# A change to a kernel

A Trainium2 kernel in Tile. Each change is traced through the code before it is run; then its result is given, and at the end why.

## The inputs

The reference program's inputs, by name, type and shape:

~~~text
L0_attn_hidden_states: float32 [8, 256, 256]
L0_attn_Wq: float32 [256, 256]
L0_attn_Wk: float32 [64, 256]
L0_attn_Wv: float32 [64, 256]
L0_attn_Wo: float32 [256, 256]
L0_ffn_gate_w: float32 [16, 256]
L0_ffn_expert_bias: float32 [16]
L0_ffn_w1: float32 [16, 256, 176]
L0_ffn_w2: float32 [16, 176, 256]
L0_ffn_w3: float32 [16, 256, 176]
L0_ffn_sw1: float32 [256, 352]
L0_ffn_sw2: float32 [352, 256]
L0_ffn_sw3: float32 [256, 352]
L0_c: float32 [8, 256]
L0_wmod: float32 [256, 1536]
~~~

## The kernel

This version passes the check below. Parts that the changes do not touch are left out, as marked.

~~~python
import math
from contextlib import ExitStack
import concourse.bass as bass
import concourse.tile as tile
from concourse import mybir
from concourse.masks import make_identity
from concourse._compat import with_exitstack
F32 = mybir.dt.float32
BF16 = mybir.dt.bfloat16
I32 = mybir.dt.int32
U32 = mybir.dt.uint32
AF = mybir.ActivationFunctionType
ALU = mybir.AluOpType
AX = mybir.AxisListType
PSUM = bass.MemoryType.PSUM
P = 128
B, S, HID = 8, 256, 256
NT = S // P
NK = HID // P
H, KV, D = 8, 2, 32
REP = H // KV
NH = H + 2 * KV
SW = 64
SCALAR = 256.0
QK_EPS = 1e-6
LN_EPS = 1e-5
SOFTCAP = 30.0
SIG_MIN = -87.0
E, INTER, NSH = 16, 176, 2
TOPK, G, TOPK_G = 4, 4, 2
EG = E // G
NE = E + NSH
NTOK = B * S
CAP = NTOK
MAXT = TOPK * NTOK // P + E - 1
W13 = 2 * INTER
HALF = INTER // 2
Q0 = P + SW
LIVE = P + Q0
HIDDEN = -16.0
ROW = HID + 2 * E
EARLY = 4
SH = NSH * INTER
SHC = [(c, min(P, SH - c)) for c in range(0, SH, P)]
WITHIN = "counts of tokens bound it: see MAXT and CAP"
ENG = mybir.EngineType
NOWHERE = float(1 << 20)
GROUPS = ((0, 1), (2, 3), (4, 5), (6,), (7,))
ORDERED = {ENG.PE, ENG.DVE, ENG.Activation}
BEHIND = mybir.DependencyInfo(mybir.DependencyClass.NoSync, mybir.DependencyReason.DATA)
# ... lines 51 to 69 left out
):
    nc = tc.nc
    const = ctx.enter_context(tc.tile_pool(name="const", bufs=1))
    keep = ctx.enter_context(tc.tile_pool(name="keep", bufs=B))
    mctx = ctx.enter_context(ExitStack())
    mp = mctx.enter_context(tc.tile_pool(name="modw", bufs=1, side="right"))
    c_sb = const.tile([B, HID], F32)
    nc.sync.dma_start(out=c_sb, in_=c_in)
    wmod_sb = mp.tile([P, NK, 6 * HID], F32)
    wmod_v = wmod.rearrange("(k p) n -> p k n", p=P)
    def load_mod(n):
        nc.sync.dma_start(
            out=wmod_sb[:, :, n * 512 : (n + 1) * 512], in_=wmod_v[:, :, n * 512 : (n + 1) * 512]
        )
    load_mod(0)
    xs = []
    for b in range(B):
        xs.append(keep.tile([P, NT, HID], F32, tag="x", name=f"x_{b}"))
    def load_x(b):
        nc.sync.dma_start(out=xs[b], in_=x_in[b].rearrange("(t p) d -> p t d", p=P))
    load_x(0)
    wqkv_sb = const.tile([P, NK, NH * D], F32)
    nc.sync.dma_start(out=wqkv_sb, in_=wqkvT.rearrange("(k p) n -> p k n", p=P))
    rope_sb = const.tile([P, NT, 2, D], F32)
    nc.sync.dma_start(out=rope_sb, in_=rope.rearrange("(t p) a d -> p t a d", p=P))
    load_x(1)
    for n in (1, 2):
        load_mod(n)
    wo_sb = const.tile([P, NK, HID], F32)
    nc.sync.dma_start(out=wo_sb, in_=woT.rearrange("(k p) n -> p k n", p=P))
    gw_sb = const.tile([P, NK, E], F32)
    nc.sync.dma_start(out=gw_sb, in_=gate_wT.rearrange("(k p) n -> p k n", p=P))
    bias_sb = const.tile([P, E], F32)
    nc.sync.dma_start(
        out=bias_sb,
        in_=expert_bias.rearrange("(o e) -> o e", o=1).to_broadcast([P, E]),
    )
    for b in range(2, B):
        load_x(b)
    ident = const.tile([P, P], F32)
    make_identity(nc, ident)
    nhalf = const.tile([P, NT * NH], F32)
    nc.gpsimd.memset(nhalf, -0.5)
    identb = const.tile([P, P], BF16)
    nc.gpsimd.tensor_copy(identb, ident)
    maskb = const.tile([P, LIVE], BF16)
    nc.gpsimd.memset(maskb, 0.0)
    for lo, n in ((0, P), (P, Q0)):
        nc.gpsimd.affine_select(
            out=maskb[:, lo : lo + n], in_=maskb[:, lo : lo + n], compare_op=ALU.is_ge, fill=HIDDEN,
            base=0, pattern=[[1, n]], channel_multiplier=-1,
        )
        nc.gpsimd.affine_select(
            out=maskb[:, lo : lo + n], in_=maskb[:, lo : lo + n], compare_op=ALU.is_ge, fill=HIDDEN,
            base=SW - 1, pattern=[[-1, n]], channel_multiplier=1,
        )
    pmask = const.tile([P, P], F32)
    nc.gpsimd.memset(pmask, -1.0)
    nc.scalar.activation(pmask, pmask, AF.Exp, scale=SOFTCAP)
    NPROB = 3
    probs = [const.tile([P, 2, P + S], F32, name=f"probs_{i}") for i in range(NPROB)]
    for pr in probs:
        nc.gpsimd.tensor_copy(
            pr[:, :, LIVE : P + S], pmask[:, 0 : S - Q0].unsqueeze(1).to_broadcast([P, 2, S - Q0])
        )
    lowG = const.tile([P, G, G], F32)
    nc.gpsimd.memset(lowG, 1.0)
    nc.gpsimd.affine_select(
        out=lowG, in_=lowG, compare_op=ALU.is_gt, fill=0.0,
        base=0, pattern=[[1, G], [-1, G]], channel_multiplier=0,
    )
    before = const.tile([P, P], F32)
    nc.gpsimd.memset(before, 1.0)
    nc.gpsimd.affine_select(
        out=before, in_=before, compare_op=ALU.is_gt, fill=0.0,
        base=0, pattern=[[1, P]], channel_multiplier=-1,
    )
    ones = const.tile([P, P], F32)
    nc.gpsimd.memset(ones, 1.0)
    mps_ctx = ctx.enter_context(ExitStack())
    mps = mps_ctx.enter_context(tc.tile_pool(name="modps", bufs=2, space=PSUM))
    st = const.tile([P, B, NT, 6], F32)
    mv = const.tile([P, B, NT, 2], F32)
    rs = const.tile([P, B, NT], F32)
    nmr = const.tile([P, B, NT], F32)
    def stats(b0, b1):
        for b in range(b0, b1):
            for t in range(NT):
                nc.vector.bn_stats(st[:, b, t, :], xs[b][:, t, :])
                nc.vector.bn_aggr(mv[:, b, t, :], st[:, b, t, :])
        nc.vector.tensor_scalar(rs[:, b0:b1], mv[:, b0:b1, :, 1], LN_EPS, None, ALU.add)
        n = (b1 - b0) * NT
        nc.gpsimd.tensor_tensor(
            rs[:, b0:b1], rs[:, b0:b1], nhalf[:, 0:n].rearrange("p (b t) -> p b t", t=NT), ALU.pow
        )
        nc.vector.scalar_tensor_tensor(
            nmr[:, b0:b1], mv[:, b0:b1, :, 0], -1.0, rs[:, b0:b1], ALU.mult, ALU.mult
        )
    gates = mp.tile([B, 2, HID], F32)
    modT = const.tile([P, 4, NK, B], F32)
    mod_sb = mp.tile([B, 6, HID], F32)
    pt = mps.tile([P, NK, B], F32, tag="pt", name="cT_ps")
    for k in range(NK):
        nc.tensor.transpose(pt[:, k, :], c_sb[:, k * P : (k + 1) * P], ident[:B, :B])
    cT = mp.tile([P, NK, B], F32)
    nc.vector.tensor_copy(cT, pt)
    sig = mp.tile([P, NK, B], F32)
    nc.vector.tensor_scalar(sig, cT, SIG_MIN, None, ALU.max)
    nc.scalar.activation(sig, sig, AF.Exp, scale=-1.0)
    nc.vector.tensor_scalar(sig, sig, 1.0, None, ALU.add)
    nc.vector.reciprocal(sig, sig)
    scT = mp.tile([P, NK, B], F32)
    nc.vector.tensor_tensor(scT, cT, sig, ALU.mult)
    stats(0, 1)
    mod_flat = mod_sb.rearrange("p a d -> p (a d)")
    def modulation(n):
        pm = mps.tile([B, 512], F32, tag="pm", name=f"mod_ps_{n}")
        for k in range(NK):
            nc.tensor.matmul(
                out=pm,
                lhsT=scT[:, k, :],
                rhs=wmod_sb[:, k, n * 512 : (n + 1) * 512],
                start=(k == 0),
                stop=(k == NK - 1),
            )
        nc.scalar.copy(mod_flat[:, n * 512 : (n + 1) * 512], pm)
    def columns(i, a):
        nc.vector.tensor_scalar(mod_sb[:, a + 1, :], mod_sb[:, a + 1, :], 1.0, None, ALU.add)
        pt2 = mps.tile([P, 2, NK, B], F32, tag="pt", name=f"modT_ps_{i}")
        for j in range(2):
            for k in range(NK):
                nc.tensor.transpose(
                    pt2[:, j, k, :], mod_sb[:, a + j, k * P : (k + 1) * P], ident[:B, :B]
                )
        nc.vector.tensor_copy(modT[:, i : i + 2], pt2)
    modulation(0)
    columns(0, 0)
    wv = wqkv_sb[:, :, (H + KV) * D :].rearrange("p k (h d) -> p k h d", d=D)
    wvm = mp.tile([P, NK, KV], F32)
    nc.vector.tensor_reduce(wvm, wv, AX.X, ALU.add)
    nc.vector.scalar_tensor_tensor(
        wv, wvm.unsqueeze(3).to_broadcast([P, NK, KV, D]), -1.0 / D, wv, ALU.mult, ALU.add
    )
    stats(1, 2)
    modulation(1)
    modulation(2)
    columns(2, 3)
    for i, a in enumerate((2, 5)):
        g = mod_sb[:, a, :]
        sgn = mp.tile([B, HID], F32, tag="sgn", name=f"sgn_{i}")
        nc.vector.tensor_scalar(sgn, g, 0.0, 2.0, ALU.is_ge, ALU.mult)
        mag = mp.tile([B, HID], F32, tag="mag", name=f"mag_{i}")
        nc.vector.scalar_tensor_tensor(mag, g, -1.0, g, ALU.mult, ALU.max)
        nc.vector.tensor_scalar(mag, mag, 0.25, None, ALU.max)
        nc.vector.scalar_tensor_tensor(gates[:, i, :], sgn, -1.0, mag, ALU.add, ALU.mult)
    gates_d = tc.dram_tile([2, B, HID], F32, name="gates_d")
    nc.sync.dma_start(out=gates_d.rearrange("a b d -> b a d"), in_=gates)
    def apart(ins, group):
        i = ins.ins if hasattr(ins, "ins") else ins
        if group in written:
            tc.declare_no_dep(i, group=group, reason="rows of their own")
        written.add(group)
        tc.add_to_no_dep_group(group, i)
    written = set()
    NB = NTOK // P
    acc = const.tile([P, E], F32)
    nc.vector.memset(acc, 0.0)
    first = const.tile([P, E], F32)
    nc.gpsimd.iota(
        first, pattern=[[CAP, E]], base=1, channel_multiplier=0,
        allow_small_or_imprecise_dtypes=True,
    )
    home = const.tile([P, NB], F32)
    for g in GROUPS:
        nc.gpsimd.iota(
            home[:, g[0] * NT : (g[-1] + 1) * NT], pattern=[[P - TOPK * NTOK, len(g) * NT]],
            base=g[0] * S - NTOK, channel_multiplier=1, allow_small_or_imprecise_dtypes=True,
        )
    tno = const.tile([E, MAXT], F32)
# ... lines 249 to 252 left out
    eno = const.tile([P, E], F32)
# ... lines 254 to 257 left out
    start = const.tile([E, 1], F32)
# ... lines 259 to 262 left out
    upto = const.tile([E, E], F32)
    nc.gpsimd.memset(upto, 1.0)
    nc.gpsimd.affine_select(
        out=upto, in_=upto, compare_op=ALU.is_ge, fill=0.0,
        base=0, pattern=[[1, E]], channel_multiplier=-1,
    )
    rows_d = tc.dram_tile([E * CAP + P, ROW], F32, name="rows_d")
    none = const.tile([P, ROW], F32)
    nc.gpsimd.memset(none[:, 0 : HID + E], 0.0)
    nc.gpsimd.memset(none[:, HID + E : ROW], NOWHERE)
    yt = tc.dram_tile([(TOPK * NTOK + MAXT * P), HID], F32, name="yt")
    apart_to = const.tile([P, MAXT], F32)
    nc.gpsimd.iota(
        apart_to, pattern=[[P, MAXT]], base=TOPK * NTOK, channel_multiplier=1,
        allow_small_or_imprecise_dtypes=True,
    )
    pno = const.tile([P, 1], F32)
    nc.gpsimd.iota(
        pno, pattern=[[0, 1]], base=0, channel_multiplier=1, allow_small_or_imprecise_dtypes=True,
    )
    mctx.close()
    mps_ctx.close()
    w13 = const.tile([P, NK, E, W13], F32)
    w2_sb = const.tile([HALF, 2, E, HID], F32)
    sw13_sb = const.tile([P, NK, 2, SH], F32)
    sw2_sb = const.tile([P, len(SHC), HID], F32)
    h2T = const.tile([P, NK, B, S], F32)
    def clear_rows():
        nc.sync.dma_start(
            out=rows_d[0 : E * CAP, :].rearrange("(e p) w -> p e w", e=E)[0:P],
            in_=none.unsqueeze(1).to_broadcast([P, E, ROW]),
        )
        nc.sync.dma_start(out=rows_d[E * CAP :, :], in_=none)
    def load_experts():
        for half, w in enumerate((sw1, sw3)):
            nc.sync.dma_start(
                out=sw13_sb[:, :, half, :], in_=w.rearrange("(k p) h -> p k h", p=P)
            )
        for i, (c, n) in enumerate(SHC):
            nc.sync.dma_start(out=sw2_sb[:n, i, :], in_=sw2[c : c + n, :])
        for e0 in range(0, E, EG):
            for half, w in enumerate((w1, w3)):
                for k in range(NK):
                    nc.sync.dma_start(
                        out=w13[:, k, e0 : e0 + EG, half * INTER : (half + 1) * INTER],
                        in_=w[e0 : e0 + EG, k * P : (k + 1) * P, :].rearrange("e p h -> p e h"),
                    )
        for i in range(2):
            nc.sync.dma_start(
                out=w2_sb[:, i], in_=w2[:, i * HALF : (i + 1) * HALF, :].rearrange("e p d -> p e d")
            )
    with ExitStack() as actx:
        actx.enter_context(tc.manual_schedule(engines=ORDERED))
        wk = actx.enter_context(tc.tile_pool(name="wk", bufs=2))
        ps_m = actx.enter_context(tc.tile_pool(name="ps_m", bufs=2, space=PSUM))
        ps_s = actx.enter_context(tc.tile_pool(name="ps_s", bufs=2, space=PSUM))
        ps_o = actx.enter_context(tc.tile_pool(name="ps_o", bufs=2, space=PSUM))
        def misc(name):
            return ps_m.tile([P, 512], F32, tag="mm", name=name)
        def transposed(src, name):
            pt = misc(f"pt_{name}").rearrange("p (k s) -> p k s", k=NK)
            for k in range(NK):
                for t in range(NT):
                    nc.tensor.transpose(
                        pt[:, k, t * P : (t + 1) * P], src[:, t, k * P : (k + 1) * P], ident
                    )
            return pt
        def modulate(dst, pt, i, b):
            for k in range(NK):
                nc.scalar.activation(
                    dst[:, k], pt[:, k], AF.Identity,
                    bias=modT[:, i, k, b : b + 1], scale=modT[:, i + 1, k, b : b + 1],
                )
        x1n, hTs, rs_q, qkvs, units, turned, pvs, ats, aTs, pws, x2n, pts, lgs, gas, hids, sqs, pays = (
            {} for _ in range(17)
        )
        puts = []
        powers = []
        def power(out, in_):
            powers.append(nc.gpsimd.tensor_tensor(out, in_, nhalf[:, 0 : in_.shape[-1]], ALU.pow))
        def put_some(n):
            for _ in range(min(n, len(puts))):
                put = puts.pop(0)()
                tc.add_manual_dep(
                    getattr(put, "ins", put), getattr(powers[-1], "ins", powers[-1]).name, BEHIND,
                    reason="powers first",
                )
        def norm_stage(b):
            xn = wk.tile([P, NT, HID], F32, tag="xn", name=f"xn_{b}")
            for t in range(NT):
                nc.scalar.activation(
                    xn[:, t, :], xs[b][:, t, :], AF.Identity,
                    bias=nmr[:, b, t : t + 1], scale=rs[:, b, t : t + 1],
                )
            x1n[b] = xn
        def turn_norm_stage(b):
            pt = transposed(x1n.pop(b), f"a{b}")
            hT = wk.tile([P, NK, S], F32, tag="hT", name=f"hT_{b}", bufs=1)
            modulate(hT, pt, 0, b)
            hTs[b] = hT
            ga = wk.tile([P, HID], F32, tag="ga", name=f"ga_{b}", bufs=3)
            nc.sync.dma_start(out=ga, in_=gates_d[0, b : b + 1, :].to_broadcast([P, HID]))
            gas[b] = ga
        def qkv_stage(b, t):
            hd = D // 2
            if t == 0:
                r = wk.tile([P, NT, H + KV, D], F32, tag="r", name=f"r_{b}", bufs=3)
                v = wk.tile([P, NT, KV, D], F32, tag="v", name=f"v_{b}", bufs=3)
                rs_q[b] = (r, v)
            r, v = rs_q[b]
            hT = hTs[b]
            pq = misc(f"pq_{b}_{t}")
            for k in range(NK):
                nc.tensor.matmul(
                    out=pq[:, 0 : NH * D],
                    lhsT=hT[:, k, t * P : (t + 1) * P],
                    rhs=wqkv_sb[:, k, :],
                    start=(k == 0),
                    stop=(k == NK - 1),
                )
            pqh = pq[:, 0 : NH * D].rearrange("p (h d) -> p h d", d=D)
            qk = pqh[:, 0 : H + KV, :]
            shape = [P, H + KV, D]
            nc.vector.tensor_tensor(
                r[:, t], qk, rope_sb[:, t, 0, :].unsqueeze(1).to_broadcast(shape), ALU.mult
            )
            rot = wk.tile([P, H + KV, D], F32, tag="rot", name=f"rot_{b}_{t}", bufs=1)
            for lo, hi in ((0, hd), (hd, 0)):
                nc.vector.tensor_tensor(
                    rot[:, :, lo : lo + hd], qk[:, :, hi : hi + hd],
                    rope_sb[:, t, 1, lo : lo + hd].unsqueeze(1).to_broadcast([P, H + KV, hd]),
                    ALU.mult,
                )
            nc.scalar.copy(v[:, t], pqh[:, H + KV : NH, :])
            nc.vector.tensor_tensor(r[:, t], r[:, t], rot, ALU.add)
        def centre_stage(b):
            r, v = rs_q[b]
            n = NT * (H + KV)
            rf = r.rearrange("p t h d -> p (t h) d")
            mean = wk.tile([P, n], F32, tag="mean", name=f"mean_{b}")
            nc.vector.tensor_reduce(mean, rf, AX.X, ALU.add)
            nc.vector.scalar_tensor_tensor(
                rf, mean.unsqueeze(2).to_broadcast([P, n, D]), -1.0 / D, rf, ALU.mult, ALU.add
            )
            m = NT * NH
            sq = wk.tile([P, m, D], F32, tag="sq", name=f"sq_{b}", bufs=1)
            nc.scalar.activation(sq[:, n:m, :], v.rearrange("p t h d -> p (t h) d"), AF.Square)
            nc.scalar.activation(sq[:, 0:n, :], rf, AF.Square)
            sqs[b] = sq
        def unit_stage(b):
            r, v = rs_q[b]
            sq = sqs.pop(b)
            rstd = wk.tile([P, NT * NH], F32, tag="rstd", name=f"rstd_{b}", bufs=3)
            nc.vector.tensor_reduce(rstd, sq, AX.X, ALU.add)
            nc.vector.tensor_scalar(rstd, rstd, D * QK_EPS, None, ALU.add)
            power(rstd, rstd)
            qkvs[b] = (r, v, rstd)
        def heads_stage(b):
            r, v, rstd = qkvs.pop(b)
            n = NT * (H + KV)
            rq = rstd[:, 0:n].rearrange("p (t h) -> p t h", t=NT)
            qn = wk.tile([P, NT, H, D], F32, tag="qn", name=f"qn_{b}", bufs=1)
            nc.vector.tensor_tensor(
                qn, r[:, :, 0:H, :],
                rq[:, :, 0:H].unsqueeze(3).to_broadcast([P, NT, H, D]), ALU.mult,
            )
            kn = wk.tile([P, NT, KV, REP, D], F32, tag="kn", name=f"kn_{b}", bufs=1)
            for t in range(NT):
                shape = [P, KV, REP, D]
                nc.vector.tensor_tensor(
                    kn[:, t], r[:, t, H : H + KV, :].unsqueeze(2).to_broadcast(shape),
                    rq[:, t, H : H + KV].unsqueeze(2).unsqueeze(3).to_broadcast(shape), ALU.mult,
                )
            va = wk.tile([P, NT, KV, D + 1], F32, tag="va", name=f"va_{b}", bufs=3)
            nc.gpsimd.memset(va[:, :, :, D : D + 1], 1.0)
            nc.vector.scalar_tensor_tensor(
                va[:, :, :, 0:D], v, math.sqrt(D),
                rstd[:, n:].rearrange("p (t h) -> p t h", t=NT).unsqueeze(3)
                .to_broadcast([P, NT, KV, D]), ALU.mult, ALU.mult,
            )
            units[b] = (qn, kn, va)
        def turn_stage(b):
            qn, kn, va = units.pop(b)
            qT = wk.tile([P, NK, S], F32, tag="qT", name=f"qT_{b}")
            kT = wk.tile([P, KV, S], F32, tag="kT", name=f"kT_{b}")
            pt = transposed(qn.rearrange("p t h d -> p t (h d)"), f"q{b}")
            nc.scalar.copy(qT, pt)
            pt = transposed(kn.rearrange("p t g r d -> p t (g r d)"), f"k{b}")
            nc.scalar.copy(kT, pt)
            turned[b] = (qT, kT, va)
        def scores(b, pr):
            qT, kT, va = turned[b]
            c = 2 * pr // REP
            ps = ps_s.tile([P, 2, 512], F32, tag="sc", name=f"sc_{b}_{pr}")
            for j in range(2):
                nc.tensor.matmul(
                    out=ps[:, j, 0:LIVE], lhsT=identb, rhs=maskb, start=True, stop=False,
                    skip_group_check=True,
                )
            for blk in range(2):
                for j in range(2):
                    r0 = ((2 * pr + j) % REP) * D
                    rows = slice(r0, r0 + D)
                    lo, n, q0 = ((P, Q0, 0), (0, P, P))[blk]
                    nc.tensor.matmul(
                        out=ps[:, j, lo : lo + n], lhsT=kT[rows, c, blk * P : (blk + 1) * P],
                        rhs=qT[rows, c, q0 : q0 + n], start=False, stop=True,
                        skip_group_check=True,
                    )
            th = probs[(4 * b + pr) % NPROB][:, :, 0:LIVE]
            nc.scalar.activation(
                th, ps[:, :, 0:LIVE], AF.Tanh, scale=SCALAR / math.sqrt(D) / SOFTCAP * D
            )
            nc.scalar.activation(th, th, AF.Exp, scale=SOFTCAP)
        def values(b, pr):
# ... lines 478 to 480 left out
            if pr % 2 == 0:
                pv = ps_o.tile([P, NT, REP, D + 1], F32, tag="pv", name=f"pv_{b}_{c}")
# ... lines 483 to 496 left out
        def average(b, c):
            pv = pvs.pop((b, c))
            if c == 0:
                ats[b] = wk.tile([P, NT, HID], F32, tag="at", name=f"at_{b}", bufs=1)
            at = ats[b][:, :, c * P : (c + 1) * P].rearrange("p t (h d) -> p t h d", d=D)
            rec = wk.tile([P, NT, REP], F32, tag="rec", name=f"rec_{b}_{c}")
            nc.vector.reciprocal(rec, pv[:, :, :, D])
            nc.vector.tensor_tensor(
                at, pv[:, :, :, 0:D], rec.unsqueeze(3).to_broadcast([P, NT, REP, D]), ALU.mult
            )
        def turn_average_stage(b):
            pts[b] = transposed(ats.pop(b), f"o{b}")
        def project_stage(b):
            aT = wk.tile([P, NK, S], F32, tag="aT", name=f"aT_{b}", bufs=1)
            nc.scalar.copy(aT, pts.pop(b))
            aTs[b] = aT
        def project_stage2(b):
            aT = aTs.pop(b)
            pw = misc(f"pw_{b}").rearrange("p (t d) -> p t d", t=NT)
            for t in range(NT):
                for k in range(NK):
                    nc.tensor.matmul(
                        out=pw[:, t, :], lhsT=aT[:, k, t * P : (t + 1) * P], rhs=wo_sb[:, k, :],
                        start=(k == 0), stop=(k == NK - 1),
                    )
            pws[b] = pw
        def residual_stage(b):
            ao = wk.tile([P, NT, HID], F32, tag="ao", name=f"ao_{b}", bufs=1)
            nc.vector.tensor_tensor(
                ao, pws.pop(b), gas.pop(b).unsqueeze(1).to_broadcast([P, NT, HID]), ALU.mult
            )
            nc.vector.tensor_tensor(xs[b], xs[b], ao, ALU.add)
            for t in range(NT):
                nc.vector.bn_stats(st[:, b, t, :], xs[b][:, t, :])
                nc.vector.bn_aggr(mv[:, b, t, :], st[:, b, t, :])
            nc.vector.tensor_scalar(rs[:, b], mv[:, b, :, 1], LN_EPS, None, ALU.add)
            power(rs[:, b], rs[:, b])
        def norm2_stage(b):
            xn = wk.tile([P, NT, HID], F32, tag="xn2", name=f"xn2_{b}", bufs=1)
            for t in range(NT):
                nc.vector.tensor_scalar(
                    xn[:, t, :], xs[b][:, t, :], mv[:, b, t, 0:1], rs[:, b, t : t + 1],
                    ALU.subtract, ALU.mult,
                )
            x2n[b] = xn
        def turn_norm2_stage(b):
            pts[b] = transposed(x2n.pop(b), f"f{b}")
        def modulate2_stage(b):
            modulate(h2T[:, :, b, :], pts.pop(b), 2, b)
        def gate_stage(b):
            pr = misc(f"pr_{b}")[:, 0 : NT * E].rearrange("p (t e) -> p t e", t=NT)
            for t in range(NT):
                for k in range(NK):
                    nc.tensor.matmul(
                        out=pr[:, t, :], lhsT=h2T[:, k, b, t * P : (t + 1) * P], rhs=gw_sb[:, k, :],
                        start=(k == 0), stop=(k == NK - 1),
                    )
            i = next(i for i, g in enumerate(GROUPS) if b in g)
            if b == GROUPS[i][0]:
                lgs[i] = wk.tile([P, 2 * NT, E], F32, tag="sg", name=f"sg_{i}", bufs=4)
            t0 = (b - GROUPS[i][0]) * NT
            nc.vector.tensor_scalar(lgs[i][:, t0 : t0 + NT], pr, SIG_MIN, None, ALU.max)
        def back_stage(b):
            i = next(i for i, g in enumerate(GROUPS) if b in g)
            if b == GROUPS[i][0]:
                pays[i] = wk.tile([P, 2 * NT, ROW], F32, tag="pay", name=f"pay_{i}", bufs=3)
            t0 = (b - GROUPS[i][0]) * NT
            pb = misc(f"pb_{b}").rearrange("p (t d) -> p t d", t=NT)
            for t in range(NT):
                for k in range(NK):
                    nc.tensor.transpose(
                        pb[:, t, k * P : (k + 1) * P], h2T[:, k, b, t * P : (t + 1) * P], ident
                    )
            nc.scalar.copy(pays[i][:, t0 : t0 + NT, 0:HID], pb)
        def shared_up(b0, i):
            c, n = SHC[i]
            if i == 0:
                hids[b0] = wk.tile([P, len(SHC), NT, S], F32, tag="hsh", name=f"hsh_{b0}", bufs=1)
            hsh = hids[b0]
            pus = ps_s.tile([P, 2, NT, S], F32, tag="sc", name=f"us_{b0}_{i}")
# ... lines 577 to 583 left out
            si = wk.tile([P, NT, S], F32, tag="qT", name=f"sis_{b0}_{i}")
            nc.scalar.activation(si[:n], pus[:n, 0], AF.Silu)
            nc.vector.tensor_tensor(hsh[:n, i], si[:n], pus[:n, 1], ALU.mult)
        def shared_down(b):
# ... lines 588 to 596 left out
            z = wk.tile([P, NT, HID], F32, tag="ao", name=f"z_{b}", bufs=1)
            gb = wk.tile([P, HID], F32, tag="gb", name=f"gb_{b}", bufs=1)
# ... lines 599 to 603 left out
        NX = 8 - TOPK
        GONE, NIL, DONE = -1e30, -2e30, -3e30
        masked = [const.tile([P, 2 * NT, E + NX], F32, name=f"masked_{i}") for i in range(2)]
        for m in masked:
            nc.vector.memset(m[:, :, E:], NIL)
        def route_stage(i):
            n = len(GROUPS[i]) * NT
            n0 = GROUPS[i][0] * NT
            def small(shape, tag):
                return wk.tile(
                    [P, 2 * NT, *shape], F32, tag=tag, name=f"{tag}_{i}", bufs=1
                )[:, 0:n]
# ... lines 616 to 686 left out
            idx = wk.tile([P, 2 * NT, TOPK], U32, tag="idx", name=f"idx_{i}", bufs=5)[:, 0:n]
            nc.vector.tensor_scalar(idx, rtop[:, :, 0:TOPK], -1.0, None, ALU.add)
            pay = pays.pop(i)[:, 0:n]
            def put(t, k):
                def issue():
                    ins = nc.gpsimd.indirect_dma_start(
                        out=rows_d[:, :],
                        out_offset=bass.IndirectOffsetOnAxis(ap=idx[:, t, k : k + 1], axis=0),
                        in_=pay[:, t, :], in_offset=None,
                    )
                    apart(ins, "put")
                    return ins
                return issue
# ... lines 700 to 712 left out
            nc.vector.tensor_tensor(
                pay[:, :, HID : HID + E], re, ws.unsqueeze(2).to_broadcast([P, n, E]), ALU.mult
            )
            puts.extend(put(t, k) for t in range(n) for k in range(TOPK))
        routes = []
        def route_some(n):
            for _ in range(n):
                if routes and next(routes[0], routes) is routes:
                    routes.pop(0)
        todo = [(shared_up, b0, i) for b0 in range(0, EARLY, NT) for i in range(len(SHC))]
        for b0 in range(EARLY - NT, -1, -NT):
            at_ = (b0 // NT + 1) * len(SHC)
            todo[at_:at_] = [(shared_down, b0), (shared_down, b0 + 1)]
        def shared_some(n):
            for _ in range(min(n, len(todo))):
                f, *args = todo.pop(0)
                f(*args)
        def when(f, b, *args):
            if 0 <= b < B:
                f(b, *args)
        for b in range(2):
            norm_stage(b)
            turn_norm_stage(b)
            for t in range(NT):
                qkv_stage(b, t)
            centre_stage(b)
            if b == 0:
                unit_stage(b)
                heads_stage(b)
                turn_stage(b)
        stats(2, B)
        norm_stage(2)
        for b in range(B + 2):
            when(scores, b, 0)
            when(unit_stage, b + 1)
            when(values, b - 1, 3)
            when(average, b - 1, 1)
            route_some(1)
            when(norm2_stage, b - 2)
            when(scores, b, 1)
            when(turn_norm_stage, b + 2)
            route_some(1)
            when(scores, b, 2)
            when(turn_average_stage, b - 1)
            when(values, b, 0)
            when(project_stage, b - 1)
            when(heads_stage, b + 1)
            when(qkv_stage, b + 2, 0)
            when(qkv_stage, b + 2, 1)
            when(scores, b, 3)
            when(project_stage2, b - 1)
            when(turn_norm2_stage, b - 2)
            when(norm_stage, b + 3)
            when(modulate2_stage, b - 2)
            put_some(1)
            when(values, b, 2)
            put_some(7)
            when(residual_stage, b - 1)
            when(turn_stage, b + 1)
            when(centre_stage, b + 2)
            route_some(1)
            when(values, b, 1)
            when(average, b, 0)
            when(back_stage, b - 2)
            when(gate_stage, b - 2)
            if b == 0:
                clear_rows()
                load_experts()
            for i, g in enumerate(GROUPS):
                if g[-1] == b - 2:
                    routes.append(route_stage(i))
            if b >= B - 1:
                route_some(2)
            if b == B:
                shared_some(10)
        route_some(99)
        put_some(len(puts))
        shared_some(99)
    tp = ctx.enter_context(tc.tile_pool(name="tp", bufs=1))
    tctx = ctx.enter_context(ExitStack())
    hp = tctx.enter_context(tc.tile_pool(name="hp", bufs=3))
    ps_u = ctx.enter_context(tc.tile_pool(name="ps_u", bufs=4, space=PSUM))
    ps_t = ctx.enter_context(tc.tile_pool(name="ps_t", bufs=2, space=PSUM))
    ps_y = ctx.enter_context(tc.tile_pool(name="ps_y", bufs=2, space=PSUM))
    pc = ps_t.tile([E, 8], F32, tag="t", name="pc")
    nc.tensor.matmul(out=pc[:, 0:1], lhsT=acc, rhs=ones[:, 0:1], start=True, stop=True)
    nti = tp.tile([E, 1], I32)
    nc.vector.tensor_scalar(nti, pc[:, 0:1], float(P - 1), None, ALU.add)
    nc.vector.tensor_scalar(nti, nti, P.bit_length() - 1, None, ALU.arith_shift_right)
    ntf = tp.tile([E, 1], F32)
    nc.vector.tensor_copy(ntf, nti)
    lastr = tp.tile([E, 1], F32)
    nc.vector.tensor_scalar(lastr, pc[:, 0:1], -float(P), 0.0, ALU.add, ALU.max)
    pc2 = ps_t.tile([E, 8], F32, tag="t", name="pc2")
    nc.tensor.matmul(out=pc2[:, 0:1], lhsT=upto, rhs=ntf, start=True, stop=True)
    cum = tp.tile([E, 1], F32)
    nc.vector.tensor_copy(cum, pc2[:, 0:1])
    prev = tp.tile([E, 1], F32)
    nc.vector.tensor_tensor(prev, cum, ntf, ALU.subtract)
    past = tp.tile([E, MAXT], F32)
    nc.vector.tensor_scalar(past, tno, cum, None, ALU.is_ge)
    mine = tp.tile([E, MAXT], F32)
    nc.vector.scalar_tensor_tensor(mine, tno, prev, past, ALU.is_ge, ALU.subtract)
    at_row = tp.tile([E, MAXT], F32)
    nc.vector.tensor_scalar(at_row, tno, prev, float(P), ALU.subtract, ALU.mult)
    again = tp.tile([E, MAXT], F32)
# ... lines 819 to 822 left out
    pj = ps_t.tile([P, 3, MAXT], F32, tag="t", name="pj")
# ... lines 824 to 826 left out
    tab = tp.tile([1, 2, MAXT], I32)
    nc.vector.tensor_scalar(tab[:, 1, :], pj[0:1, 1, :], float(E * CAP), None, ALU.add)
    whose = tp.tile([P, MAXT], F32)
    nc.vector.tensor_scalar(whose, pj[:, 0, :], float(E - 1), None, ALU.min)
    nc.vector.tensor_copy(tab[:, 0, :], whose[0:1, :])
    its = tp.tile([P, MAXT, E], F32)
# ... lines 833 to 836 left out
    done = tp.tile([P, MAXT], F32)
    nc.vector.tensor_scalar(done, pj[:, 2, :], pno, NOWHERE, ALU.is_gt, ALU.mult)
    xts, hts, sels = {}, {}, {}
    def fetch(j):
        r = nc.values_load(
            tab[0:1, 1, j : j + 1], engines=(ENG.SP,), min_val=0, max_val=E * CAP,
            skip_runtime_bounds_check_because=WITHIN,
        )
        x = hp.tile([P, ROW], F32, tag="xr", name=f"xr_{j}", bufs=6)
        nc.sync.dma_start(out=x, in_=rows_d[bass.ds(r, P), :])
        xts[j] = x
    def turn(j):
        x = xts[j]
        pt = ps_t.tile([P, NK, P], F32, tag="t", name=f"xt_{j}")
        for k in range(NK):
            nc.tensor.transpose(pt[:, k, :], x[:, k * P : (k + 1) * P], ident)
        xT = hp.tile([P, NK, P], F32, tag="xT", name=f"xT_{j}")
        nc.scalar.copy(xT, pt)
        xts[j] = xT
        both = hp.tile([P, 2, E], F32, tag="both", name=f"both_{j}")
# ... lines 857 to 860 left out
        sel = hp.tile([P, 2], F32, tag="sel", name=f"sel_{j}", bufs=6)
        nc.vector.tensor_reduce(sel, both, AX.X, ALU.add)
        to = hp.tile([P, 1], U32, tag="to", name=f"to_{j}", bufs=8)
# ... lines 864 to 867 left out
    def up(j):
# ... lines 869 to 873 left out
        pu = ps_u.tile([P, W13], F32, tag="u", name=f"u_{j}")
# ... lines 875 to 880 left out
        h = hp.tile([P, INTER], F32, tag="h", name=f"h_{j}")
# ... lines 882 to 884 left out
    def flip(j):
        h, e = hts[j]
        ph = ps_t.tile([HALF, 2, P], F32, tag="t", name=f"ph_{j}")
        for i in range(2):
            nc.tensor.transpose(ph[:, i, :], h[:, i * HALF : (i + 1) * HALF], ident)
        hT = hp.tile([HALF, 2, P], F32, tag="hT", name=f"hT_{j}")
        nc.scalar.copy(hT, ph)
        hts[j] = (hT, e)
    def down(j):
        h, e = hts.pop(j)
        py = ps_y.tile([P, HID], F32, tag="y", name=f"py_{j}")
        for i in range(2):
            nc.tensor.matmul(
                out=py, lhsT=h[:, i, :],
                rhs=w2_sb[:, i, bass.ds(e, 1), :].rearrange("p o d -> p (o d)"),
                start=(i == 0), stop=(i == 1),
            )
        sel, to = sels.pop(j)
        y = hp.tile([P, HID], F32, tag="yr", name=f"yr_{j}", bufs=4)
        nc.vector.tensor_scalar(y, py, sel[:, 0:1], None, ALU.mult)
        apart(
            nc.gpsimd.indirect_dma_start(
                out=yt[:, :], out_offset=bass.IndirectOffsetOnAxis(ap=to[:, 0:1], axis=0),
                in_=y, in_offset=None,
# ... lines 909 to 912 left out
    for i in range(MAXT + stages[-1][1]):
        for stage, late in stages:
            if 0 <= i - late < MAXT:
                stage(i - late)
    tctx.close()
    ep = ctx.enter_context(tc.tile_pool(name="ep", bufs=3))
    gots = {}
    def collect(b):
        got = ep.tile([P, NT, TOPK, HID], F32, tag="got", name=f"got_{b}")
        for k in range(TOPK):
            nc.sync.dma_start(
                out=got[:, :, k, :],
                in_=yt[k * NTOK + b * S : k * NTOK + (b + 1) * S, :].rearrange(
                    "(t p) d -> p t d", p=P
                ),
            )
        gb = ep.tile([P, HID], F32, tag="gb", name=f"gb_{b}")
        nc.sync.dma_start(out=gb, in_=gates_d[1, b : b + 1, :].to_broadcast([P, HID]))
        gots[b] = (got, gb)
    def combine(b, py=None):
        got, gb = gots.pop(b)
        o = ep.tile([P, NT, HID], F32, tag="o", name=f"o_{b}")
        nc.vector.tensor_tensor(o, got[:, :, 0, :], got[:, :, 1, :], ALU.add)
        o2 = ep.tile([P, NT, HID], F32, tag="o2", name=f"o2_{b}")
# ... lines 937 to 949 left out
    for b0 in range(EARLY, B, NT):
        hsh = ep.tile([P, len(SHC), NT, S], F32, tag="hsh", name=f"hsh_{b0}", bufs=2)
        for i, (c, n) in enumerate(SHC):
            pus = [ps_u.tile([P, NT, S], F32, tag="u", name=f"us_{b0}_{i}_{a}") for a in range(2)]
# ... lines 954 to 960 left out
            si = ep.tile([P, NT, S], F32, tag="sis", name=f"sis_{b0}_{i}", bufs=2)
            nc.scalar.activation(si[:n], pus[0][:n], AF.Silu)
            nc.vector.tensor_tensor(hsh[:n, i], si[:n], pus[1][:n], ALU.mult)
        for bb in range(NT):
            b = b0 + bb
            py = ps_y.tile([P, NT, HID], F32, tag="y", name=f"pz_{b}")
# ... lines 967 to 974 left out
def _rope_tables(np):
    inv = np.float32(1.0) / np.power(
        np.float32(1000000.0), np.arange(0, D, 2, dtype=np.float32) / np.float32(D)
    ).astype(np.float32)
    freqs = np.arange(S, dtype=np.float32)[:, None] * inv[None, :]
    cos, sin = np.cos(freqs), np.sin(freqs)
    return np.stack(
        [np.concatenate([cos, cos], -1), np.concatenate([-sin, sin], -1)], axis=1
    ).astype(np.float32)
def kernel(**inputs):
# ... lines 985 to 1011 left out
    for name, v in feeds:
        v = _np.ascontiguousarray(v)
        arrays[f"in_{name}_dram"] = v
        args.append(
            nc.dram_tensor(
# ... lines 1017 to 1019 left out
    args.append(nc.dram_tensor("out_0_dram", (B, S, HID), F32, kind="ExternalOutput").ap())
# ... lines 1021 to 1025 left out
~~~

## The check

Each version is built for the chip and then run in the instruction-level simulator with its race detector on. The run must end, and the outputs must be finite and agree with the reference within bounds. A version can fail by a data race, a semaphore race, a deadlock, NaN or inf, wrong values, a read of memory that it has not written, or a refusal by the build. The simulator fills memory that was never written with NaN and refuses most reads of bytes that still belong to an earlier tile. Tile gives a tile its slot at its first write; tiles of one tag take their slots in the order in which the code first writes them, while other ready work may be reordered; a deadlock over slots is found when the kernel is built.

## Change 1, to the kernel above

~~~diff
--- before.py
+++ after.py
@@ -93,8 +93,8 @@
     rope_sb = const.tile([P, NT, 2, D], F32)
     nc.sync.dma_start(out=rope_sb, in_=rope.rearrange("(t p) a d -> p t a d", p=P))
     load_x(1)
-    for n in (1, 2):
-        load_mod(n)
+    load_x(2)
+    load_mod(1)
     wo_sb = const.tile([P, NK, HID], F32)
     nc.sync.dma_start(out=wo_sb, in_=woT.rearrange("(k p) n -> p k n", p=P))
     gw_sb = const.tile([P, NK, E], F32)
@@ -104,7 +104,9 @@
         out=bias_sb,
         in_=expert_bias.rearrange("(o e) -> o e", o=1).to_broadcast([P, E]),
     )
-    for b in range(2, B):
+    load_x(3)
+    load_mod(2)
+    for b in range(4, B):
         load_x(b)
     ident = const.tile([P, P], F32)
     make_identity(nc, ident)
@@ -146,84 +148,13 @@
     )
     ones = const.tile([P, P], F32)
     nc.gpsimd.memset(ones, 1.0)
-    mps_ctx = ctx.enter_context(ExitStack())
-    mps = mps_ctx.enter_context(tc.tile_pool(name="modps", bufs=2, space=PSUM))
     st = const.tile([P, B, NT, 6], F32)
     mv = const.tile([P, B, NT, 2], F32)
     rs = const.tile([P, B, NT], F32)
     nmr = const.tile([P, B, NT], F32)
-    def stats(b0, b1):
-        for b in range(b0, b1):
-            for t in range(NT):
-                nc.vector.bn_stats(st[:, b, t, :], xs[b][:, t, :])
-                nc.vector.bn_aggr(mv[:, b, t, :], st[:, b, t, :])
-        nc.vector.tensor_scalar(rs[:, b0:b1], mv[:, b0:b1, :, 1], LN_EPS, None, ALU.add)
-        n = (b1 - b0) * NT
-        nc.gpsimd.tensor_tensor(
-            rs[:, b0:b1], rs[:, b0:b1], nhalf[:, 0:n].rearrange("p (b t) -> p b t", t=NT), ALU.pow
-        )
-        nc.vector.scalar_tensor_tensor(
-            nmr[:, b0:b1], mv[:, b0:b1, :, 0], -1.0, rs[:, b0:b1], ALU.mult, ALU.mult
-        )
-    gates = mp.tile([B, 2, HID], F32)
     modT = const.tile([P, 4, NK, B], F32)
-    mod_sb = mp.tile([B, 6, HID], F32)
-    pt = mps.tile([P, NK, B], F32, tag="pt", name="cT_ps")
-    for k in range(NK):
-        nc.tensor.transpose(pt[:, k, :], c_sb[:, k * P : (k + 1) * P], ident[:B, :B])
-    cT = mp.tile([P, NK, B], F32)
-    nc.vector.tensor_copy(cT, pt)
-    sig = mp.tile([P, NK, B], F32)
-    nc.vector.tensor_scalar(sig, cT, SIG_MIN, None, ALU.max)
-    nc.scalar.activation(sig, sig, AF.Exp, scale=-1.0)
-    nc.vector.tensor_scalar(sig, sig, 1.0, None, ALU.add)
-    nc.vector.reciprocal(sig, sig)
     scT = mp.tile([P, NK, B], F32)
-    nc.vector.tensor_tensor(scT, cT, sig, ALU.mult)
-    stats(0, 1)
-    mod_flat = mod_sb.rearrange("p a d -> p (a d)")
-    def modulation(n):
-        pm = mps.tile([B, 512], F32, tag="pm", name=f"mod_ps_{n}")
-        for k in range(NK):
-            nc.tensor.matmul(
-                out=pm,
-                lhsT=scT[:, k, :],
-                rhs=wmod_sb[:, k, n * 512 : (n + 1) * 512],
-                start=(k == 0),
-                stop=(k == NK - 1),
-            )
-        nc.scalar.copy(mod_flat[:, n * 512 : (n + 1) * 512], pm)
-    def columns(i, a):
-        nc.vector.tensor_scalar(mod_sb[:, a + 1, :], mod_sb[:, a + 1, :], 1.0, None, ALU.add)
-        pt2 = mps.tile([P, 2, NK, B], F32, tag="pt", name=f"modT_ps_{i}")
-        for j in range(2):
-            for k in range(NK):
-                nc.tensor.transpose(
-                    pt2[:, j, k, :], mod_sb[:, a + j, k * P : (k + 1) * P], ident[:B, :B]
-                )
-        nc.vector.tensor_copy(modT[:, i : i + 2], pt2)
-    modulation(0)
-    columns(0, 0)
-    wv = wqkv_sb[:, :, (H + KV) * D :].rearrange("p k (h d) -> p k h d", d=D)
-    wvm = mp.tile([P, NK, KV], F32)
-    nc.vector.tensor_reduce(wvm, wv, AX.X, ALU.add)
-    nc.vector.scalar_tensor_tensor(
-        wv, wvm.unsqueeze(3).to_broadcast([P, NK, KV, D]), -1.0 / D, wv, ALU.mult, ALU.add
-    )
-    stats(1, 2)
-    modulation(1)
-    modulation(2)
-    columns(2, 3)
-    for i, a in enumerate((2, 5)):
-        g = mod_sb[:, a, :]
-        sgn = mp.tile([B, HID], F32, tag="sgn", name=f"sgn_{i}")
-        nc.vector.tensor_scalar(sgn, g, 0.0, 2.0, ALU.is_ge, ALU.mult)
-        mag = mp.tile([B, HID], F32, tag="mag", name=f"mag_{i}")
-        nc.vector.scalar_tensor_tensor(mag, g, -1.0, g, ALU.mult, ALU.max)
-        nc.vector.tensor_scalar(mag, mag, 0.25, None, ALU.max)
-        nc.vector.scalar_tensor_tensor(gates[:, i, :], sgn, -1.0, mag, ALU.add, ALU.mult)
     gates_d = tc.dram_tile([2, B, HID], F32, name="gates_d")
-    nc.sync.dma_start(out=gates_d.rearrange("a b d -> b a d"), in_=gates)
     def apart(ins, group):
         i = ins.ins if hasattr(ins, "ins") else ins
         if group in written:
@@ -280,20 +211,20 @@
     nc.gpsimd.iota(
         pno, pattern=[[0, 1]], base=0, channel_multiplier=1, allow_small_or_imprecise_dtypes=True,
     )
-    mctx.close()
-    mps_ctx.close()
-    w13 = const.tile([P, NK, E, W13], F32)
-    w2_sb = const.tile([HALF, 2, E, HID], F32)
-    sw13_sb = const.tile([P, NK, 2, SH], F32)
-    sw2_sb = const.tile([P, len(SHC), HID], F32)
-    h2T = const.tile([P, NK, B, S], F32)
     def clear_rows():
         nc.sync.dma_start(
             out=rows_d[0 : E * CAP, :].rearrange("(e p) w -> p e w", e=E)[0:P],
             in_=none.unsqueeze(1).to_broadcast([P, E, ROW]),
         )
         nc.sync.dma_start(out=rows_d[E * CAP :, :], in_=none)
+    h2T = const.tile([P, NK, B, S], F32)
     def load_experts():
+        mctx.close()
+        wp = ctx.enter_context(tc.tile_pool(name="wp", bufs=1, side="right"))
+        w13 = wp.tile([P, NK, E, W13], F32)
+        w2_sb = wp.tile([HALF, 2, E, HID], F32)
+        sw13_sb = wp.tile([P, NK, 2, SH], F32)
+        sw2_sb = wp.tile([P, len(SHC), HID], F32)
         for half, w in enumerate((sw1, sw3)):
             nc.sync.dma_start(
                 out=sw13_sb[:, :, half, :], in_=w.rearrange("(k p) h -> p k h", p=P)
@@ -311,6 +242,7 @@
             nc.sync.dma_start(
                 out=w2_sb[:, i], in_=w2[:, i * HALF : (i + 1) * HALF, :].rearrange("e p d -> p e d")
             )
+        return w13, w2_sb, sw13_sb, sw2_sb
     with ExitStack() as actx:
         actx.enter_context(tc.manual_schedule(engines=ORDERED))
         wk = actx.enter_context(tc.tile_pool(name="wk", bufs=2))
@@ -347,6 +279,66 @@
                     getattr(put, "ins", put), getattr(powers[-1], "ins", powers[-1]).name, BEHIND,
                     reason="powers first",
                 )
+        def condition_stage(_):
+            pt = misc("cT_ps")[:, 0 : NK * B].rearrange("p (k b) -> p k b", k=NK)
+            for k in range(NK):
+                nc.tensor.transpose(pt[:, k, :], c_sb[:, k * P : (k + 1) * P], ident[:B, :B])
+            cT = wk.tile([P, NK, B], F32, tag="rec", name="cT")
+            nc.vector.tensor_copy(cT, pt)
+            sig = wk.tile([P, NK, B], F32, tag="rec", name="sig")
+            nc.vector.tensor_scalar(sig, cT, SIG_MIN, None, ALU.max)
+            nc.scalar.activation(sig, sig, AF.Exp, scale=-1.0)
+            nc.vector.tensor_scalar(sig, sig, 1.0, None, ALU.add)
+            nc.vector.reciprocal(sig, sig)
+            nc.vector.tensor_tensor(scT, cT, sig, ALU.mult)
+        def columns_stage(i):
+            pt = misc(f"modT_ps_{i}")[:, 0 : 2 * NK * B].rearrange("p (j k b) -> p j k b", j=2, k=NK)
+            for j in range(2):
+                for kb in range(NK):
+                    c0 = (3 * i + j) * HID + kb * P
+                    for k in range(NK):
+                        nc.tensor.matmul(
+                            out=pt[:, j, kb, :], lhsT=wmod_sb[:, k, c0 : c0 + P], rhs=scT[:, k, :],
+                            start=(k == 0), stop=(k == NK - 1),
+                        )
+            nc.vector.tensor_copy(modT[:, 2 * i], pt[:, 0])
+            nc.vector.tensor_scalar(modT[:, 2 * i + 1], pt[:, 1], 1.0, None, ALU.add)
+        def rows_stage(_):
+            pm = misc("gates_ps")[:B].rearrange("p (i d) -> p i d", i=2)
+            for i in range(2):
+                c0 = (3 * i + 2) * HID
+                for k in range(NK):
+                    nc.tensor.matmul(
+                        out=pm[:, i, :], lhsT=scT[:, k, :], rhs=wmod_sb[:, k, c0 : c0 + HID],
+                        start=(k == 0), stop=(k == NK - 1),
+                    )
+            g = mp.tile([B, 2, HID], F32)
+            nc.scalar.copy(g, pm)
+            sgn = mp.tile([B, 2, HID], F32)
+            nc.vector.tensor_scalar(sgn, g, 0.0, 2.0, ALU.is_ge, ALU.mult)
+            mag = mp.tile([B, 2, HID], F32)
+            nc.vector.scalar_tensor_tensor(mag, g, -1.0, g, ALU.mult, ALU.max)
+            nc.vector.tensor_scalar(mag, mag, 0.25, None, ALU.max)
+            nc.vector.scalar_tensor_tensor(g, sgn, -1.0, mag, ALU.add, ALU.mult)
+            nc.sync.dma_start(out=gates_d.rearrange("a b d -> b a d"), in_=g)
+        def fold_stage(_):
+            wv = wqkv_sb[:, :, (H + KV) * D :].rearrange("p k (h d) -> p k h d", d=D)
+            wvm = wk.tile([P, NK, KV], F32, tag="rec", name="wvm")
+            nc.vector.tensor_reduce(wvm, wv, AX.X, ALU.add)
+            nc.vector.scalar_tensor_tensor(
+                wv, wvm.unsqueeze(3).to_broadcast([P, NK, KV, D]), -1.0 / D, wv, ALU.mult, ALU.add
+            )
+        def moments(b):
+            for t in range(NT):
+                nc.vector.bn_stats(st[:, b, t, :], xs[b][:, t, :])
+                nc.vector.bn_aggr(mv[:, b, t, :], st[:, b, t, :])
+            nc.vector.tensor_scalar(rs[:, b], mv[:, b, :, 1], LN_EPS, None, ALU.add)
+            power(rs[:, b], rs[:, b])
+        def stats_stage(b):
+            moments(b)
+            nc.vector.scalar_tensor_tensor(
+                nmr[:, b], mv[:, b, :, 0], -1.0, rs[:, b], ALU.mult, ALU.mult
+            )
         def norm_stage(b):
             xn = wk.tile([P, NT, HID], F32, tag="xn", name=f"xn_{b}")
             for t in range(NT):
@@ -526,11 +518,7 @@
                 ao, pws.pop(b), gas.pop(b).unsqueeze(1).to_broadcast([P, NT, HID]), ALU.mult
             )
             nc.vector.tensor_tensor(xs[b], xs[b], ao, ALU.add)
-            for t in range(NT):
-                nc.vector.bn_stats(st[:, b, t, :], xs[b][:, t, :])
-                nc.vector.bn_aggr(mv[:, b, t, :], st[:, b, t, :])
-            nc.vector.tensor_scalar(rs[:, b], mv[:, b, :, 1], LN_EPS, None, ALU.add)
-            power(rs[:, b], rs[:, b])
+            moments(b)
         def norm2_stage(b):
             xn = wk.tile([P, NT, HID], F32, tag="xn2", name=f"xn2_{b}", bufs=1)
             for t in range(NT):
@@ -730,59 +718,67 @@
         def when(f, b, *args):
             if 0 <= b < B:
                 f(b, *args)
-        for b in range(2):
-            norm_stage(b)
-            turn_norm_stage(b)
-            for t in range(NT):
-                qkv_stage(b, t)
-            centre_stage(b)
-            if b == 0:
-                unit_stage(b)
-                heads_stage(b)
-                turn_stage(b)
-        stats(2, B)
-        norm_stage(2)
+        when(condition_stage, 0)
+        when(stats_stage, 0)
+        when(columns_stage, 0)
+        when(norm_stage, 0)
+        when(turn_norm_stage, 0)
+        when(fold_stage, 0)
+        when(qkv_stage, 0, 0)
+        when(qkv_stage, 0, 1)
+        when(stats_stage, 1)
+        when(norm_stage, 1)
+        when(turn_norm_stage, 1)
+        when(centre_stage, 0)
+        when(rows_stage, 0)
+        when(unit_stage, 0)
+        when(qkv_stage, 1, 0)
+        when(qkv_stage, 1, 1)
+        when(stats_stage, 2)
+        when(norm_stage, 2)
+        when(heads_stage, 0)
+        when(turn_stage, 0)
+        when(centre_stage, 1)
+        when(columns_stage, 1)
+        clear_rows()
+        w13, w2_sb, sw13_sb, sw2_sb = load_experts()
         for b in range(B + 2):
             when(scores, b, 0)
             when(unit_stage, b + 1)
-            when(values, b - 1, 3)
+            put_some(6)
+            when(norm2_stage, b - 2)
+            when(turn_norm_stage, b + 2)
             when(average, b - 1, 1)
+            when(turn_norm2_stage, b - 2)
+            when(turn_average_stage, b - 1)
+            when(scores, b, 1)
+            when(project_stage, b - 1)
+            when(modulate2_stage, b - 2)
             route_some(1)
-            when(norm2_stage, b - 2)
-            when(scores, b, 1)
-            when(turn_norm_stage, b + 2)
+            when(values, b, 0)
+            when(qkv_stage, b + 2, 0)
+            when(gate_stage, b - 2)
+            when(back_stage, b - 2)
             route_some(1)
             when(scores, b, 2)
-            when(turn_average_stage, b - 1)
-            when(values, b, 0)
-            when(project_stage, b - 1)
+            when(values, b, 1)
+            when(project_stage2, b - 1)
             when(heads_stage, b + 1)
-            when(qkv_stage, b + 2, 0)
+            when(average, b, 0)
             when(qkv_stage, b + 2, 1)
             when(scores, b, 3)
-            when(project_stage2, b - 1)
-            when(turn_norm2_stage, b - 2)
+            when(residual_stage, b - 1)
+            put_some(2)
+            when(values, b, 2)
+            when(turn_stage, b + 1)
+            when(values, b, 3)
+            when(centre_stage, b + 2)
+            when(stats_stage, b + 3)
             when(norm_stage, b + 3)
-            when(modulate2_stage, b - 2)
-            put_some(1)
-            when(values, b, 2)
-            put_some(7)
-            when(residual_stage, b - 1)
-            when(turn_stage, b + 1)
-            when(centre_stage, b + 2)
-            route_some(1)
-            when(values, b, 1)
-            when(average, b, 0)
-            when(back_stage, b - 2)
-            when(gate_stage, b - 2)
-            if b == 0:
-                clear_rows()
-                load_experts()
             for i, g in enumerate(GROUPS):
                 if g[-1] == b - 2:
                     routes.append(route_stage(i))
-            if b >= B - 1:
-                route_some(2)
+            route_some(1 if b < B - 1 else 3)
             if b == B:
                 shared_some(10)
         route_some(99)
@@ -905,7 +901,7 @@
         apart(
             nc.gpsimd.indirect_dma_start(
                 out=yt[:, :], out_offset=bass.IndirectOffsetOnAxis(ap=to[:, 0:1], axis=0),
-                in_=y, in_offset=None,
+                in_=y, in_offset=None, compute_op=ALU.add,
             ),
             "done",
         )
~~~

### Trace

1. Hunks in order.
 - Loads: x2 and x3 move between the `load_mod` calls; same tiles `xs[b]` and `wmod_sb`.
 - Prologue: pool `modps`, `stats`, `modulation`, `columns` and the `gates` block go; `scT` stays in `mp`; the DMA that fills `gates_d` goes from this place.
 - `mctx.close()` moves into `load_experts`, which opens `wp` (right side) and allocates `w13`, `w2_sb`, `sw13_sb`, `sw2_sb`.
 - New stages `condition_stage`, `columns_stage`, `rows_stage`, `fold_stage`, `moments`, `stats_stage`; tags `mm` and `rec`.
 - `residual_stage` calls `moments`.
 - New order of the preamble and of the loop over b.
 - `down`: the indirect DMA into `yt` gets `compute_op=ALU.add`.

2. Loads. Columns 0:512 of `wmod_sb` serve modulations 0 and 1, 512:1024 serve 2 and 3, 1024:1536 serve 4 and 5. `load_mod(0)`, `(1)`, `(2)` all remain, and x0 to x7 are each loaded once. `for b in range(4, B): load_x(b)` finishes the set.

3. `condition_stage`. `cT` and `sig` take the two slots of tag `rec` ([P,2,8], 64 bytes against 32 for [P,2,4]; the slot takes the larger). Does `wvm` as third `rec` tile block? Its slot is `cT`'s, whose last reader is `nc.vector.tensor_tensor(scT, cT, sig, ALU.mult)`, earlier on VectorE. The order is satisfiable.

4. `columns_stage(0)`: c0 = 0, 128, 256, 384, giving columns for a = 0 and 1; for i = 1, c0 starts at 768, giving a = 3 and 4. The output is [128 columns, 8 batches], lhsT [128,128], rhs [128,8]. That equals the old transposed values, and `modT[:, 2*i+1]` gets the +1. Groups in one bank run one after another; per the Trainium skill's PSUM page, a later `first_mm` clears bits, not data, so finished groups keep their values.

5. `rows_stage`: pm is [8, 2, 256], exactly one bank; c0 = 512 and 1280, a = 2 and 5. ScalarE copies PSUM to SBUF, VectorE works on SBUF, then `nc.sync.dma_start(out=gates_d.rearrange(...), in_=g)`. This is now the only writer of `gates_d`. The arithmetic matches the removed block.

6. Who reads `gates_d` before that write? `turn_norm_stage(b)` is not altered and holds `nc.sync.dma_start(out=ga, in_=gates_d[0, b : b + 1, :].to_broadcast([P, HID]))`. The old program traced the `gates_d` DMA before any stage, so every `ga` load had a write to depend on.
 The new preamble traces `when(turn_norm_stage, 0)` fifth and `when(turn_norm_stage, 1)` eleventh, and `when(rows_stage, 0)` only two entries after that. So `ga_0` and `ga_1` are read with no earlier writer of those bytes. Dependencies are derived from the traced order: for these two reads the later write is a write after read, so it is made to wait for them, not they for it.
 First trip: `ga_0` loads 256 floats of a DRAM tile never written. Second: `ga_1` likewise. Third, `ga_2` at b = 0 of the loop (`turn_norm_stage, b + 2`) follows the write and is good.

7. Are the bytes of `ga_0` used? `residual_stage(0)` runs at b = 1: `tensor_tensor(ao, pws.pop(b), gas.pop(b)...)`, then `xs[0] + ao`. Nothing replaces `gas[0]` in between. The unwritten memory is filled with NaN, and batches 0 and 1 would carry it on through `moments`. No printed line closes this; it holds on every schedule.

8. Space and lifetime of `wp`. Per partition: `w13` 2*16*352*4 = 45056, `w2_sb` 32768, `sw13_sb` 5632, `sw2_sb` 3072; the same bytes left the const pool. `mp` is closed after `columns_stage(1)` and `rows_stage`, the last readers of `wmod_sb` and `scT`, so the new tiles wait on traced accesses. The names are bound in the outer body by `w13, w2_sb, sw13_sb, sw2_sb = load_experts()` before `shared_up` or `up` run.

9. PSUM: `ps_m` 2 banks, `ps_s` 2 tiles of 4 KiB = 4, `ps_o` 2: eight. `modps` is gone, so nothing extra stands beside them.

10. Loop order, tag `mm` (2 slots). At b = 2: `turn_norm_stage(4)` is emptied by `modulate`, then `turn_norm2_stage(0)` and `turn_average_stage(1)` hold both slots, and `project_stage(1)` and `modulate2_stage(0)` empty them before `qkv_stage(4,0)` asks for one. `pts` keys 0 and 1 are distinct. No cycle.
 Slots of `probs`: `scores(b,3)` reuses the buffer of pr 0 (4b+3 and 4b are equal mod 3) after `values(b,0)`; `scores(b+1,0)` reuses that of pr 1 after `values(b,1)`. Closed.
 Tag `sq` (1 slot): `centre_stage(1)` follows `unit_stage(0)`; `centre_stage(2)` follows `unit_stage(1)`. Tag `at` (1): `turn_average_stage(b-1)` precedes `average(b,0)`.
 Last trips: at b = 9 only b-2 = 7 stages remain, and `norm2_stage(7)` follows `residual_stage(7)` of b = 8.

11. `put_some(6)` at b = 0: `puts` is empty, so no power index is asked for. `powers` is already filled by `stats_stage`.

12. `down`. The DMA now adds to `yt` rows. Does anything write `yt` first? The printed uses are the allocation `yt = tc.dram_tile(...)`, this DMA and `collect`'s read. `clear_rows` covers only `rows_d`. The DMA page of the Trainium skill says an accumulate reads its destination and writes it later, so each row is read before any write of it: never-written bytes again, and NaN plus y stays NaN. Was a row meant to collect several addends? `collect` reads `yt[k * NTOK + b * S ...]`, one row per token and choice, added in `combine`, so a plain write was the whole need. The lines of `turn` that form `to` are partly left out; the finding does not need them.

13. Weighing. Two faults of the same kind hold on every schedule: `ga_0`/`ga_1` read `gates_d` before its only write, and the accumulate reads a `yt` that no printed line writes. The first is met earlier, in the preamble. Both would also show as NaN downstream; the root is the read of memory never written, so the forecast is G, with E as the nearest other naming.

Verdict before the run: it reads memory that it has not written, or goes out of bounds (chance of passing: 3 in 100).

### Result

The version produced NaN or inf.

~~~text
NonfiniteError: gates_d_144 has 32768 nan elements, 100%
~~~

## Trying a fix

Step 6 found it: the `ga_0` load reads never-written `gates_d`. The 32768 elements are the [P, HID] broadcast, 128*256, all NaN. The loads must be traced after `rows_stage`; `heads_stage` leaves that stage's late place intact. Step 12's accumulate into `yt` is mended too.

~~~diff
--- before.py
+++ after.py
@@ -353,7 +353,4 @@
             modulate(hT, pt, 0, b)
             hTs[b] = hT
-            ga = wk.tile([P, HID], F32, tag="ga", name=f"ga_{b}", bufs=3)
-            nc.sync.dma_start(out=ga, in_=gates_d[0, b : b + 1, :].to_broadcast([P, HID]))
-            gas[b] = ga
         def qkv_stage(b, t):
             hd = D // 2
@@ -434,4 +431,7 @@
             )
             units[b] = (qn, kn, va)
+            ga = wk.tile([P, HID], F32, tag="ga", name=f"ga_{b}", bufs=3)
+            nc.sync.dma_start(out=ga, in_=gates_d[0, b : b + 1, :].to_broadcast([P, HID]))
+            gas[b] = ga
         def turn_stage(b):
             qn, kn, va = units.pop(b)
@@ -902,5 +902,5 @@
             nc.gpsimd.indirect_dma_start(
                 out=yt[:, :], out_offset=bass.IndirectOffsetOnAxis(ap=to[:, 0:1], axis=0),
-                in_=y, in_offset=None, compute_op=ALU.add,
+                in_=y, in_offset=None,
             ),
             "done",
~~~

`heads_stage(0)` follows `rows_stage`, so every `ga` load depends on the write of `gates_d`, and each still precedes its `residual_stage`. At most three `ga` tiles are live, which fits `bufs=3`. Space is unchanged. The plain write into `yt` needs no earlier contents. The remaining risk is the new stage order against left-out lines of routing and `values`, which the early NaN kept from being tested. Chance of passing: 87 in 100.

The patched version passed the check.

The pass bears out that `ga` loads issued after `rows_stage` cure the NaN, and that the new stage order holds in the simulator; the patched version was not run on a chip. The message names no load, so `ga_0` is a likely reading. Dropping `compute_op=ALU.add` was not tested alone, and it takes back that line of the change. The loads give up their earlier place; `unit_stage`, first called right after `rows_stage`, would also do.

## Why change 1 failed

Tile takes dependencies from the order in which the code issues accesses, so the dependencies that it derives never make a load wait for a write that the code issues later; they make the write wait for the load. In the original kernel the `gates_d` DMA stood before every stage, which protected the same loads.

A chip would be harmed too: nothing puts the write before those loads, so the attention output of batches 0 and 1 would be multiplied by whatever the DRAM held (not run).

The trace in hindsight. Step 6 decided it: "`ga_0` and `ga_1` are read with no earlier writer of those bytes". Its positions, fifth, eleventh and two entries later, recount correctly. The run reported NaN at the `gates_d` source itself, where step 13 forecast a read of unwritten memory and placed NaN "downstream". So step 13 and the verdict name the wrong kind of failure, though the right root. The accumulate of step 12 was never tested by itself: the patched version drops it together with the move of the loads. That step also leans on left-out lines for there being no other writer of `yt`.

To carry over. When a change moves the write of a DRAM tile from a prologue into a later stage, list every load that needs the written values and check that each is issued after the write, because Tile derives no wait of a load on a write that the code issues later.
